# A change to a kernel

A Trainium2 kernel in raw Bass. Each change is traced through the code before it is run; then its result is given, and at the end why.

## The inputs

From the reference program:

~~~python
kernel_name = 'mk_gnn_resnorm_d2_gnn_r32_81ebd7'
~~~

The reference program's inputs, by name, type and shape:

~~~text
x: float32 [3125, 256]
src: int32 [53125]
dst: int32 [53125]
edge_attr_64: float32 [53125, 64]
edge_weight: float32 [53125]
L0_gnn_W1: float32 [256, 256]
L0_gnn_b1: float32 [256]
L0_gnn_W2: float32 [256, 256]
L0_gnn_b2: float32 [256]
L1_gnn_eps: float32 []
L1_gnn_ee_w1: float32 [64, 256]
L1_gnn_ee_b1: float32 [256]
L1_gnn_ee_w2: float32 [256, 256]
L1_gnn_ee_b2: float32 [256]
L1_gnn_w1: float32 [256, 1024]
L1_gnn_b1: float32 [1024]
L1_gnn_g1: float32 [1024]
L1_gnn_be1: float32 [1024]
L1_gnn_w2: float32 [1024, 1024]
L1_gnn_b2: float32 [1024]
L1_gnn_g2: float32 [1024]
L1_gnn_be2: float32 [1024]
L1_gnn_w3: float32 [1024, 256]
L1_gnn_b3: float32 [256]
L1_gnn_bn_g: float32 [256]
L1_gnn_bn_b: float32 [256]
~~~

## The kernel

This version passes the check below. Parts that the changes do not touch are left out, as marked.

~~~python
from contextlib import ExitStack
import concourse.bass as bass
from concourse import mybir
F32 = mybir.dt.float32
F32R = mybir.dt.float32r
I32 = mybir.dt.int32
ALU = mybir.AluOpType
ACT = mybir.ActivationFunctionType
AX_X = mybir.AxisListType.X
N, E, D, ED, H = 3125, 53125, 256, 64, 1024
P = 128
BLOCKS = -(-N // P)
TILES = E // N
LAST_ROWS = N - (BLOCKS - 1) * P
LAST_TILES = -(-E // P) - (BLOCKS - 1) * TILES
ROWS_PADDED = BLOCKS * P
EDGES_PADDED = BLOCKS * TILES * P
EDGES = [1, 4]
# ... lines 19 to 24 stand in the diff
ENDING = 3
CHUNKS = [(0, 6), (6, 6), (12, 5)]
KD = D // 128
KH = H // 128
ROWS, LOW = 33, 32
LN_EPS = 1e-5
NORM_EPS = 1e-12
SLOPE = 0.2
SUMS = 10
def wait(eng, sem, value):
    if isinstance(value, int) and value <= 0:
        return
    eng.wait_ge(sem, value)
class Near:
# ... lines 39 to 41 left out
        self.steps = [(-1, TILES - edge, edge), (0, 0, 4)] + [(0, j, m) for j, m in PAIRS[2:]] + [(1, 0, edge)]
        self.slot = [0]
        for _, _, m in self.steps:
            self.slot.append(self.slot[-1] + m)
    def fills(self, p, j):
        early = j < LAST_TILES or j >= TILES - self.edge
        return p + 1 if early else p
    def row_free(self, p, k):
        if p == 0:
            return 0
        if k < 2:
# ... lines 53 to 59 stand in the diff
        if k < 2:
            return SUMS * (q - 1) + 2
        if PAIRS[k][0] + PAIRS[k][1] <= TILES - self.edge:
            return SUMS * (q - 1) + k + 1
        return SUMS * q + 1
OH_SLOTS = TILES + 2 * EDGES[-1]
OH_GROUPS = [(0, 0), (1, 1), (2, 3), (4, 5), (6, 8), (9, 9)]
# ... lines 67 to 81 left out
        ins = dve.tensor_scalar(out_[:, i, :], lanes, which[:, i:i + 1], None, ALU.is_equal)
# ... lines 83 to 88 left out
    first = 1 if isinstance(b, int) and b == 0 else 0
    last = LAST_PAIRS if is_last(b) else SUMS
    return [c for c in range(first, last)]
def exists(b):
    return not isinstance(b, int) or 0 <= b < BLOCKS
# ... lines 94 to 101 left out
def sum_steps_at(p):
    first = 1 if isinstance(p, int) and p == 1 else 0
    last = LAST_PAIRS if isinstance(p, int) and p == 0 else SUMS
    return [c for c in range(first, last)]
def sum_inc_at(p, c):
    if isinstance(p, int) and p == 1 and c == 1:
        return 2
    if isinstance(p, int) and p == 0 and c == LAST_PAIRS - 1:
        return SUMS - c
    return 1
def gnn_program(nc, x, xT, src, dst, weight, attrT, w1T, w2T, bias01, bias02, eps_in, ee_w1, ee_b1row, ee_b1,
                ee_w2, ee_b2, m_w1, m_b1, m_g1, m_be1, m_w2, m_b2, m_g2, m_be2, m_w3, m_b3, bn_g, bn_b,
# ... lines 114 to 120 stand in the diff
        def psum(name, shape, ctx):
            return ctx.enter_context(nc.psum_tensor(name, shape, F32))
        def sem(name, ctx=keep):
            return ctx.enter_context(nc.semaphore(name))
        dst_f = sb("dst_f", [P, BLOCKS, TILES], F32)
        rel = sb("rel", [P, BLOCKS, TILES], F32)
        lane = sb("lane", [P, 3 * P], F32)
# ... lines 128 to 133 stand in the diff
        with ExitStack() as ca:
            def sa(name, shape, dt):
                return sb(name, shape, dt, ca)
            def ma(name):
                return sem(name)
            oh = sb("oh", [P, OH_SLOTS, P], F32R)
# ... lines 140 to 151 left out
            bad = sa("bad", [P, len(EDGES), BLOCKS, TILES], F32)
            w_sb = sa("w_sb", [P, BLOCKS * TILES], F32)
            idx = [sa(f"idx{c}", [P, m], I32) for c, (_, m) in enumerate(CHUNKS)]
            bad_sum = sa("bad_sum", [P, len(EDGES)], F32)
# ... lines 156 to 166 stand in the diff
            ones0 = sa("ones0", [128, P], F32R)
            eb1 = sa("eb1", [P, D], F32)
# ... lines 169 to 175 left out
            s_r = sa("s_r", [P, 2 * D], F32)
# ... lines 177 to 212 left out
            s_ready = ma("s_ready")
# ... lines 214 to 216 left out
            edge_dense = ma("edge_dense")
            dd = ma("dd")
            da = ma("da")
            dd_end = [ma(f"dd_end{n}") for n in range(ENDING)]
# ... lines 221 to 226 stand in the diff
            N_CONST = 16 * 14
            def ending(b):
                return isinstance(b, int) and b >= BLOCKS - ENDING
# ... lines 230 to 233 left out
            def after(eng, counter, b, n):
                made, at = counter(b)
                if exists(b):
                    wait(eng, made, at + n)
# ... lines 238 to 245 left out
            def rows(ap, b):
                return ap[bass.ds(b * P, P), :]
        with ExitStack() as cb:
# ... lines 249 to 259 left out
            w2_low = s2("w2_low", [128, KH, H], F32R)
            w3_low = s2("w3_low", [128, KH, D], F32R)
            w1_high = s2("w1_high", [128, KD, H], F32R)
            a1 = s2("a1", [128, 2, KH, P], F32R)
            ident_r = s2("ident_r", [P, P], F32R)
            place(raw_base + 8 * 4 * D)
            w3_high = s2("w3_high", [128, KH, D], F32R)
            a2 = s2("a2", [128, 2, KH, P], F32R)
# ... lines 268 to 278 stand in the diff
            hbx = s2("hbx", [P, D], F32)
            x1f = s2("x1f", [P, D], F32)
# ... lines 281 to 312 left out
            z_done = [m2(f"z_done{n}") for n in range(2)]
# ... lines 314 to 318 left out
            a_ready = [m2(f"a_ready{n}") for n in range(2)]
            y_done = m2("y_done")
            fin = m2("fin")
# ... lines 322 to 328 stand in the diff
            FIN = 11
            X1_READ = 7
            pieces = [(w1_raw[:, k, :], w1_high[:, k, :], w1_low[:, k, :]) for k in range(KD)]
# ... lines 332 to 344 stand in the diff
        @block.sync
        def _(sp):
            def load_attr(n, c):
                j, m = CHUNKS[c]
                sp.nop(nofuse=True)
                sp.dma_start(attr[0:ED, j * P:(j + m) * P],
                             attrT[:, bass.ds((n * TILES + j) * P, m * P)]).then_inc(attr_in[c], 16)
            sp.dma_start(dst_i[:, :, :].rearrange("p b j -> p (b j)"), dst).then_inc(edges_in, 16)
            sp.dma_start(src_all[:, :], src).then_inc(src_in, 16)
            sp.dma_start(w_sb[:, :], weight).then_inc(weight_in, 16)
            sp.dma_start(we1[0:ED, :], ee_w1).then_inc(we1_in, 16)
            sp.dma_start(we1[ED:ED + 1, :], ee_b1row).then_inc(we1_in, 16)
# ... lines 357 to 413 left out
            def second_stage():
                def load_hb(p, b):
                    wait(sp, h_ready, p)
                    sp.nop(nofuse=True)
                    sp.dma_start(hbx[:, :], rows(hbase_dram, b)).then_inc(hb_in, 16)
                def load_x1(p, b):
                    wait(sp, fin, FIN * (p - 1) + X1_READ)
                    sp.nop(nofuse=True)
                    sp.dma_start(x1f[:, :], rows(x1_dram, b)).then_inc(x1_in, 16)
                def store(p, b):
                    sp.wait_ge(fin, FIN * (p + 1))
                    sp.nop(nofuse=True)
                    if is_last(b):
# ... lines 427 to 435 stand in the diff
                    sp.wait_ge(hb_stored, 16 * BLOCKS)
                def iteration(i):
                    if exists(i + 1):
                        load_hb(i + 1, block_at(i + 1))
                    if exists(i - 1):
                        load_x1(i - 1, block_at(i - 1))
                    if exists(i - 2):
                        store(i - 2, block_at(i - 2))
                def near():
# ... lines 445 to 451 left out
                    sp.dma_start(hbx[:, :], rows(x1_dram, block_at(LAST))).then_inc(x1_last_in, 16)
                    load_x1(LAST - 1, block_at(LAST - 1))
# ... lines 454 to 459 stand in the diff
                        load_x1(b, b)
                        store(b, b)
                    general_block(0)
# ... lines 463 to 473 stand in the diff
                weights += [(load_w3, k) for k in range(2)]
# ... lines 475 to 489 left out
                load_xT(BLOCKS - 1)
# ... lines 491 to 496 stand in the diff
                store_hb(BLOCKS - 1, 0)
                second_near()
# ... lines 499 to 522 left out
        def _(pool):
# ... lines 524 to 582 left out
            def second_stage():
# ... lines 584 to 586 left out
                def gather_chunk(path, q, c):
# ... lines 588 to 590 left out
                    for j in range(j0, j0 + m):
                        if j % 2 == 0:
                            wait(pool, sum_done, path.slot_free(q, j // 2))
                            pool.nop(nofuse=True)
                        pool.indirect_dma_start(
                            out=grow[:, j, :].bitcast(F32), out_offset=None, in_=table_dram,
                            in_offset=bass.IndirectOffsetOnAxis(ap=idx2[c][:, j - j0:j - j0 + 1], axis=0),
                        ).then_inc(got[j], 16)
                def row_gather(path, p, b, j):
                    if path.row_free(p, j // 2) > 0:
                        pool.wait_ge(sum_done, path.row_free(p, j // 2))
                        pool.nop(nofuse=True)
                    pool.indirect_dma_start(
                        out=grow[:, j, :].bitcast(F32), out_offset=None, in_=table_dram,
# ... lines 605 to 618 stand in the diff
                    for j in range(path.edge):
                        row_gather(path, BLOCKS, last, j)
                def general_program():
                    pool.wait_ge(table_stored, 16 * BLOCKS)
                    pool.wait_ge(edge_dense, BLOCKS)
                    def general_block(b):
                        with pool.Fori(0, BLOCKS) as n:
                            q = b * BLOCKS + n
                            for c in range(3):
                                pool.wait_ge(sum_done, General.slot_free(q, (CHUNKS[c][0] + CHUNKS[c][1] - 1) // 2))
# ... lines 629 to 637 left out
        def _(pe):
# ... lines 639 to 653 left out
            def add_tile(bank, j, slot, start, stop):
                pe.matmul(ps_sum[bank][:, :], oh[:, slot, :], msg[:, j, 0, :], start=start, stop=False,
                          skip_group_check=True)
                return pe.matmul(ps_sum[bank][:, :], oh[:, slot, :], msg[:, j, 1, :], start=False, stop=stop,
                                 skip_group_check=True)
# ... lines 659 to 749 left out
            def general_program():
# ... lines 751 to 754 left out
                def general_block(b):
# ... lines 756 to 760 left out
                    with pe.Fori(0, BLOCKS) as n:
                        q = b * BLOCKS + n
                        for k, (j0, m) in enumerate(PAIRS):
                            edge_layer(q, k, NP)
                            pe.wait_ge(oh_ready, NP * q + k + 1)
                            pe.wait_ge(message, NP * (q + 1) + k + 1)
                            for j in range(j0, j0 + m):
                                mm = add_tile(0, j, j, False, False)
                            mm.then_inc(summed, 1)
                    turn(b)
                    for part in range(3 * KD):
                        products(b, part)
                general_block(0)
# ... lines 774 to 794 stand in the diff
                    for bank in [ps_z[layer][:, n, :] for layer in range(2) for n in range(2)] + [ps_y[:, :]]:
                        for half in range(2):
                            mm = pe.matmul(bank[:, half * D:(half + 1) * D], zero2[:, :], zrow[:, :], start=half == 0,
                                           stop=half == 1, skip_group_check=True)
                    mm.then_inc(banks_written, 1)
                def add_tile(j, slot, start, stop):
                    pe.matmul(ps_s[:, 0:D], oh[:, slot, :], grow[:, j, 0:D], start=start, stop=False,
# ... lines 802 to 819 stand in the diff
                def turn_h(path, b):
                    pe.wait_ge(h_ready, b + 1)
                    wait(pe, relu_out[0 if path.skewed else 1], 2 * b)
                    for k in range(KD):
                        mm = pe.transpose(ps_tr[:, 0, k * P:(k + 1) * P], h[:, k * 128:(k + 1) * 128], ident[:, :])
                    mm.then_inc(h_turned, 1)
                def three(acc, left, right, stop):
                    for a, b in ((0, 0), (0, 1), (1, 0)):
                        mm = pe.matmul(acc, left[a], right[b], start=False, stop=stop and a == 1,
                                       skip_group_check=True)
                    return mm
                def layer1(b, n):
# ... lines 832 to 838 left out
                    mm.then_inc(z_done[0], 1)
                def layer2(b, n, first=0, end=KH):
                    if first == 0:
                        pe.wait_ge(z_open[1][n], b + 1)
                    cols = slice(n * 512, (n + 1) * 512)
                    for k in range(first, end):
                        if n == 0 and k % 4 == 0:
                            pe.wait_ge(a_ready[0], 2 * b + k // 4 + 1)
                        mm = three(z_of(1, b)[:, n, :], [a1[:, a, k, :] for a in range(2)],
# ... lines 848 to 853 stand in the diff
                    pe.wait_ge(a_ready[1], 2 * b + half + 1)
                    for k in range(half * KH // 2, (half + 1) * KH // 2):
                        mm = three(ps_y[:, 0:D], [a2[:, a, k, :] for a in range(2)],
                                   [w[:, k, :] for w in (w3_high, w3_low)], k == KH - 1)
                    if half == 1:
                        mm.then_inc(y_done, 1)
                def turn_z(path, layer, b, half, free=None):
                    if free:
                        pe.wait_ge(relu_out[free[0]], 2 * free[1] + half + 1)
                    elif layer == 0:
                        pe.wait_ge(hT_ready, b + 1)
                        wait(pe, relu_out[1], 2 * (b - 1) + half + 1)
# ... lines 866 to 870 left out
                    for c in range(4):
                        k = 4 * half + c
# ... lines 873 to 897 stand in the diff
                    layer1(i, 0)
                    layer1(i, 1)
                    sums(path, i + 1, 0, 2)
                    turn_z(path, 1, i - 1, 0)
                    turn_z(path, 1, i - 1, 1)
                    sums(path, i + 1, 2, LATE_SUM)
                    turn_z(path, 0, i, 0)
# ... lines 905 to 910 stand in the diff
                    layer2(i - 1, 0)
                    turn_h(path, i)
                    layer2(i - 1, 1)
                    sums(path, i + 1, 0, SPLIT_SUM)
# ... lines 915 to 924 left out
                def last_blocks(path):
# ... lines 926 to 940 left out
                        turn_z(path, 1, LAST, half, (1, LAST - 1))
# ... lines 942 to 955 stand in the diff
                        iteration(path, i)
                    iteration(path, LAST - 1)
                    last_blocks(path)
                def general_program():
                    enter((dd, DD * BLOCKS))
                    pe.wait_ge(w_ready, N_SPLIT)
                    pe.matmul(ps_s[:, 0:D], zero2[:, :], zrow[:, :], start=True, stop=True,
                              skip_group_check=True).then_inc(sum_done, NP)
                    def general_block(b):
                        wait(pe, h_ready, b)
# ... lines 966 to 999 left out
        def _(act):
# ... lines 1001 to 1005 left out
            def weight_highs(first, end):
                for whole, high_part, _ in pieces[first:end]:
                    act.activation(high_part, whole, ACT.Copy).then_inc(w_high, 1)
# ... lines 1009 to 1033 left out
            def deviation(b):
                after(act, dd_of, b, 6)
                act.activation(st[:, 5:6], st[:, 4:5], ACT.Sqrt, bias=ln_eps[:, :]).then_inc(da_of(b)[0], 1)
# ... lines 1037 to 1054 left out
            def near_program(path):
# ... lines 1056 to 1069 left out
                act.wait_ge(w_in, 16 * (KD + KH + 2))
                act.wait_ge(edge_net, NP * last + LAST_PAIRS)
# ... lines 1072 to 1075 left out
                norm(last)
                weight_highs(0, 1)
# ... lines 1078 to 1084 stand in the diff
                        for k in range(NP):
                            highs(General, b * BLOCKS + n, n, k)
# ... lines 1087 to 1094 left out
            def second_stage():
                def enter():
# ... lines 1097 to 1108 stand in the diff
                    act.activation(ps_z[layer][:, n, :], bias[:, at:at + 512], ACT.Copy)\
                       .then_inc(z_open[layer][n], 1)
                def open_y(b):
                    wait(act, fin, FIN * (b - 1) + 1)
                    act.activation(ps_y[:, 0:D], bias[:, 2 * H:2 * H + D], ACT.Copy).then_inc(y_open, 1)
                def h_high(b):
                    act.wait_ge(h_turned, b + 1)
                    wait(act, z_done[0], 2 * b)
                    act.activation(hT[:, 0, :], ps_tr[:, 0, 0:KD * P], ACT.Copy).then_inc(hT_high, 1)
                def deviation(layer, b):
                    act.wait_ge(ln[layer], LN * b + 3)
                    act.activation(mv[layer][:, 2:3], mv[layer][:, 1:2], ACT.Sqrt, bias=ln_eps[:, :])\
                       .then_inc(std[layer], 1)
                def normalize(layer, b, free=None):
                    act.wait_ge(ln[layer], LN * (b + 1))
                    if free:
                        act.wait_ge(turned2[free[0]], 2 * (free[1] + 1))
                    elif layer == 0:
                        wait(act, turned2[1], 2 * b)
                    else:
                        act.wait_ge(turned2[0], 2 * (b + 1))
                    act.activation(zn[:, 0:512], z_of(layer, b)[:, 0, :], ACT.Identity,
                                   bias=mv[layer][:, 4:5], scale=mv[layer][:, 3:4]).then_inc(zn_ready[layer][0], 1)
                def relu(layer, b, half):
                    gg, bb = ((g1, be1), (g2, be2))[layer]
                    if half == 0:
                        wait(act, a_ready[layer], 2 * b)
                    act.wait_ge(turned2[layer], 2 * b + half + 1)
                    for c in range(4):
                        k = 4 * half + c
                        ins = act.activation(aF[layer][:, k, :], ps_tr[:, half, c * P:(c + 1) * P], ACT.Relu,
                                             bias=bb[:, k:k + 1], scale=gg[:, k:k + 1])
                    ins.then_inc(relu_out[layer], 1)
# ... lines 1142 to 1193 left out
                def last_blocks():
# ... lines 1195 to 1211 left out
                    relu(1, LAST, 0)
                    relu(1, LAST, 1)
                    finish_std(LAST - 1, 0)
# ... lines 1215 to 1223 stand in the diff
                        iteration(i)
                    iteration(LAST - 1)
# ... lines 1226 to 1257 left out
        def _(dve):
# ... lines 1259 to 1392 left out
            def near_block(path, b, bank, places=range(NP)):
# ... lines 1394 to 1398 left out
                for s in places:
# ... lines 1400 to 1414 left out
                    if has_pair(q, k):
                        dve.wait_ge(high, NP * q + k + 1)
# ... lines 1417 to 1422 left out
                        fill(s, place)
# ... lines 1424 to 1429 stand in the diff
                        low_neighbour(0, j)
                    low_edge(k)
                near_oh(path, 0, 1)
# ... lines 1433 to 1438 stand in the diff
                near_block(path, before, 1, range(NP - 1))
                def messages(k):
                    dve.wait_ge(high, NP * last + k + 1)
# ... lines 1442 to 1454 left out
                messages(3)
# ... lines 1456 to 1461 stand in the diff
                tails(last, 1, 2)
# ... lines 1463 to 1466 left out
            def general_program():
                constants()
                dve.memset(bad[0:1, 0:1, 0:1, 0:1], 0.0).then_inc(message, NP)
# ... lines 1470 to 1490 left out
            def second_stage():
                def enter():
                    dve.memset(zero2[:, :], 0.0).then_inc(prep2, 1)
                    dve.memset(zrow[:, :], 0.0).then_inc(prep2, 1)
                    dve.tensor_copy(ident_r[:, :], ident[:, :]).then_inc(prep2, 1)
                def weight_lows(first, end):
                    for n in range(first, end):
                        whole, high_part, low_part = pieces[n]
# ... lines 1499 to 1512 stand in the diff
                    steps = [c for c in range(OH_GROUPS[group][0], OH_GROUPS[group][1] + 1) if c in sum_steps_at(p)]
                    if not steps:
                        return
                    wait(dve, sum_done, SUMS * (p - 1) + steps[-1] + 1)
                    span, j0, _ = path.steps[steps[0]]
                    m = sum(path.steps[c][2] for c in steps)
                    equal(dve, oh[:, path.slot[steps[0]]:path.slot[steps[0]] + m, :],
                          lane[:, (1 - span) * P:(2 - span) * P], rel2[:, tile_cols(block_at(p) + span, j0, m)], m)\
                        .then_inc(oh2_ready, sum(sum_inc_at(p, c) for c in steps))
                def take_h(b, steps, loaded):
                    dve.wait_ge(sum_done, steps)
                    wait(dve, hb_in, 16 * loaded)
                    wait(dve, h_turned, b)
                    base_rows = hb[LAST % 2] if isinstance(loaded, int) and loaded == 0 else hbx
                    dve.tensor_tensor(h[:, :], ps_s[:, 0:D], base_rows[:, :], ALU.add).then_inc(h_ready, 1)
                def h_low(b):
                    dve.wait_ge(hT_high, b + 1)
                    dve.tensor_tensor(hT[:, 1, :], ps_tr[:, 0, 0:KD * P], hT[:, 0, :].bitcast(F32), ALU.subtract)\
                       .then_inc(hT_ready, 1)
                def stats(layer, b, n):
                    dve.wait_ge(z_done[layer], 2 * b + n + 1)
                    dve.bn_stats(bs[layer][:, n, :], z_of(layer, b)[:, n, :]).then_inc(ln[layer], 1)
# ... lines 1535 to 1545 left out
                def normalize(layer, b, free=None):
                    if free:
                        dve.wait_ge(turned2[free[0]], 2 * (free[1] + 1))
                    elif layer == 0:
                        wait(dve, turned2[1], 2 * b)
                    else:
                        dve.wait_ge(turned2[0], 2 * (b + 1))
                    m = mv[layer]
                    dve.tensor_scalar(zn[:, 512:H], z_of(layer, b)[:, 1, :], m[:, 0:1], m[:, 3:4], ALU.subtract,
                                      ALU.mult).then_inc(zn_ready[layer][1], 1)
# ... lines 1556 to 1591 left out
                def finish3(b):
                    dve.wait_ge(fstd, 2 * b + 2)
                    step(b, 10, dve.reciprocal(fm[:, 7:8], fm[:, 3:4]))
# ... lines 1595 to 1613 stand in the diff
                    if exists(i - 2):
# ... lines 1615 to 1659 left out
                def scalars(layer, b):
                    aggregate(mv[layer][:, 0:2], bs[layer][:, :, :], ln[layer], LN * b + 2)
                    norm_scalars(layer, b)
                def last_blocks():
# ... lines 1664 to 1685 left out
                    split(1, LAST, 1)
                    finish2(LAST - 1)
                    finish3(LAST - 1)
# ... lines 1689 to 1700 stand in the diff
                        iteration(path, i)
                    iteration(path, LAST - 1)
                    last_blocks()
                def general_program():
                    enter()
                    weight_lows(0, N_SPLIT)
                    dve.wait_ge(consts2, 96)
                    dve.tensor_scalar(dst_f[:, :, :], dst_f[:, :, :], float(ROWS_PADDED), None, ALU.add).then_inc(rebased, 1)
# ... lines 1709 to 1787 left out
~~~

## The check

Each version is built for the chip and then run in the instruction-level simulator with its race detector on. The run must end, and the outputs must be finite and agree with the reference within bounds. A version can fail by a data race, a semaphore race, a deadlock, NaN or inf, wrong values, a read of memory that it has not written, or a refusal by the build. The simulator fills memory that was never written with NaN and refuses most reads of bytes that still belong to an earlier tile.

## Change 1, to the kernel above

~~~diff
--- before.py
+++ after.py
@@ -19,6 +19,8 @@
 PAIRS = [(0, 2), (2, 2), (4, 2), (6, 2), (8, 2), (10, 2), (12, 2), (14, 2), (16, 1)]
 NP = len(PAIRS)
 LAST_PAIRS = LAST_TILES // 2
+ABSENT = (BLOCKS - 2) * P
+ZERO_ROW = ROWS_PADDED
 assert LAST_TILES % 2 == 0
 LEAD = 3
 AHEAD = 4
@@ -53,7 +55,7 @@
             return SUMS * (p - 1) + 2
         if PAIRS[k][0] + PAIRS[k][1] <= TILES - self.edge:
             return 0 if p == 1 and k >= LAST_PAIRS else SUMS * (p - 1) + k + 1
-        return 1 if p == 1 else SUMS * p + 1
+        return SUMS if p == 1 else SUMS * p + 1
     def slot_free(self, q, k):
         if isinstance(q, int) and q == 0:
             return 0
@@ -114,7 +116,7 @@
                 ident_in, out):
     x1_dram = nc.dram_tensor("x1_dram", (ROWS_PADDED, D), F32).ap()
     hbase_dram = nc.dram_tensor("hbase_dram", (ROWS_PADDED, D), F32).ap()
-    table_dram = nc.dram_tensor("table_dram", (ROWS_PADDED, 2 * D), F32).ap()
+    table_dram = nc.dram_tensor("table_dram", (ROWS_PADDED + 1, 2 * D), F32).ap()
     with ExitStack() as keep:
         def sb(name, shape, dt, ctx=keep):
             return ctx.enter_context(nc.sbuf_tensor(name, shape, dt))
@@ -128,6 +130,10 @@
         level = sb("level", [1, 1], I32)
         src_all = sb("src_all", [P, BLOCKS * TILES], I32)
         ident = sb("ident", [P, P], F32)
+        early_src = sb("early_src", [P, LAST_TILES], F32)
+        early_far = sb("early_far", [P, LAST_TILES], F32)
+        early_gap = sb("early_gap", [P, LAST_TILES], F32)
+        early_idx = sb("early_idx", [P, LAST_TILES], I32)
         w_in = sem("w_in")
         eps_t = sb("eps_t", [P, 1], F32)
         ln_eps = sb("ln_eps", [P, 1], F32)
@@ -156,11 +162,12 @@
             holds = sa("holds", [1, len(EDGES)], F32)
             ones_c = sa("ones_c", [P, 1], F32)
             zero_oh = sa("zero_oh", [P, P], F32)
+            b0_raw = sa("b0_raw", [ROWS, 2, D], F32)
+            we1 = sa("we1", [ED + 1, D], F32)
+            early_end = nc.sbuf_base
             w1T_sb = sa("w1T_sb", [128, KD, D], F32)
             w2T_sb = sa("w2T_sb", [128, KD, D], F32)
-            we1 = sa("we1", [ED + 1, D], F32)
             we2 = sa("we2", [128, KD, D], F32)
-            b0_raw = sa("b0_raw", [ROWS, 2, D], F32)
             b0_sum = sa("b0_sum", [ROWS, D], F32)
             bias0 = sa("bias0", [128, D], F32R)
             lane_ones = sa("lane_ones", [128, P], F32)
@@ -221,6 +228,9 @@
             da_end = [ma(f"da_end{n}") for n in range(ENDING)]
             x1_stored, hb_stored = ma("x1_stored"), ma("hb_stored")
             table_stored = ma("table_stored")
+            zero_made, zero_stored = ma("zero_made"), ma("zero_stored")
+            early_ready, source_ready = ma("early_ready"), ma("source_ready")
+            counted, counts_copied = ma("counted"), ma("counts_copied")
             DD = 12
             DA = 5
             X_READ, TABLE_MADE, HB_MADE = 4, 10, 12
@@ -268,11 +278,13 @@
             aF = [s2(f"aF{n}", [128, KH, P], F32) for n in range(2)]
             zn = s2("zn", [P, H], F32)
             hT = s2("hT", [128, 2, KD * P], F32R)
+            source_oh, counts = w3_high, hT[:, 1, :]
             bias = s2("bias", [P, 2 * H + D], F32)
             bng, bnb = s2("bng", [P, D], F32), s2("bnb", [P, D], F32)
             place(msg_base + 8 * 16 * D)
             w2_high = s2("w2_high", [128, KH, H], F32R)
             place(msg_base + 16 * 16 * D)
+            assert nc.sbuf_base + LAST_TILES * 8 * D <= early_end
             grow = s2("grow", [P, TILES, 2 * D], F32R)
             zero2 = s2("zero2", [P, P], F32)
             zrow = s2("zrow", [P, D], F32)
@@ -322,7 +334,7 @@
             fstd = m2("fstd")
             out_stored = m2("out_stored")
             SPLIT_SUM = 3
-            LATE = 1
+            LATE = 2
             LATE_SUM = 6
             LAST_SUM = SUMS - 1
             LN = 5
@@ -332,13 +344,30 @@
             pieces += [(w2_raw[:, k, :], w2_high[:, k, :], w2_low[:, k, :]) for k in range(KH)]
             pieces += [tuple(w[:, k:k + KH // 2, :] for w in (w3_raw, w3_high, w3_low)) for k in (0, KH // 2)]
             N_SPLIT = len(pieces)
-            COPIES = [6, 9, 11, 12]
-            assert COPIES[-1] == N_SPLIT
+            HALVES = 2 * N_SPLIT
+            LAYER_1, LAYER_2 = 2 * KD, 2 * (KD + KH)
+            assert HALVES == LAYER_2 + 4
             def flat(part, half):
                 if len(part.shape) == 3:
                     part = part.rearrange("p a b -> p (a b)")
                 return part[:, half * 512:(half + 1) * 512]
             LAST = BLOCKS - 1
+            def half_bank(m):
+                if m < 2:
+                    return ps_z[0][:, m, :]
+                if m < 14:
+                    return (ps_z[1][:, 0, :], ps_z[1][:, 1, :], ps_y[:, :], ps_tr[:, 1, :])[(m - 2) % 4]
+                if m < LAYER_2:
+                    return (ps_z[1][:, 0, :], ps_z[1][:, 1, :], ps_y[:, :])[(m - 14) % 3]
+                return (ps_y[:, :], ps_z[0][:, 0, :], ps_z[0][:, 1, :], ps_y[:, :])[m - LAYER_2]
+            def half_bank_free(m):
+                if m < 6:
+                    return 0
+                if m < 17:
+                    return m - 3
+                if m < LAYER_2:
+                    return m - 2
+                return (LAYER_2, 0, 0, LAYER_2 + 1)[m - LAYER_2]
             def z_of(layer, p):
                 return ps_z[0] if layer == 1 and isinstance(p, int) and p == LAST else ps_z[layer]
         block = keep.enter_context(nc.Block())
@@ -427,9 +456,10 @@
                         sp.dma_start(out[b * P:N, :], res[0:LAST_ROWS, :]).then_inc(out_stored, 16)
                     else:
                         sp.dma_start(rows(out, b), res[:, :]).then_inc(out_stored, 16)
-                def enter():
+                def load_biases():
                     for source, at, width in ((m_b1, 0, H), (m_b2, H, H), (m_b3, 2 * H, D)):
                         sp.dma_start(bias[:, at:at + width], source).then_inc(bias_in, 16)
+                def enter():
                     for tile, source in ((g1, m_g1), (be1, m_be1), (g2, m_g2), (be2, m_be2), (bng, bn_g), (bnb, bn_b)):
                         sp.dma_start(tile[:, :], source).then_inc(consts2, 16)
                     sp.wait_ge(x1_stored, 16 * BLOCKS)
@@ -454,6 +484,7 @@
                     for p in range(LAST - 2, BLOCKS):
                         store(p, block_at(p))
                 def general():
+                    load_biases()
                     enter()
                     def general_block(b):
                         load_hb(b, b)
@@ -463,11 +494,15 @@
                     with sp.Fori(1, BLOCKS - 1) as b:
                         general_block(b)
                     general_block(BLOCKS - 1)
-                return near, general
-            second_near, second_general = second_stage()
+                return load_biases, near, general
+            load_biases, second_near, second_general = second_stage()
             with sp.If(lvl > 0):
                 load_xs(0)
                 load_xT(0)
+                sp.wait_ge(zero_made, 1)
+                for b in range(BLOCKS - 2, BLOCKS):
+                    sp.dma_start(rows(table_dram, b), s_r[:, :]).then_inc(zero_stored, 16)
+                sp.dma_start(table_dram[ZERO_ROW:ZERO_ROW + 1, :], s_r[0:1, :]).then_inc(zero_stored, 16)
                 for c in range(3):
                     load_near_attr(1, c)
                 weights = [(load_w2, k) for k in range(KH)] + [(load_w1, k) for k in range(KD)]
@@ -491,6 +526,8 @@
                 store_table(BLOCKS - 3, 0)
                 load_xr(BLOCKS - 1)
                 store_hb(BLOCKS - 3, 0)
+                sp.wait_ge(s_ready, BLOCKS)
+                load_biases()
                 store_table(BLOCKS - 2, 1)
                 store_table(BLOCKS - 1, 0)
                 store_hb(BLOCKS - 2, 1)
@@ -605,14 +642,46 @@
                         in_offset=bass.IndirectOffsetOnAxis(
                             ap=src_all[:, b * TILES + j:b * TILES + j + 1], axis=0),
                     ).then_inc(got[j], 16)
+                def early_sources(first):
+                    pool.tensor_copy(early_src[:, :], src_all[:, first:first + LAST_TILES]).then_inc(early_ready, 1)
+                    pool.wait_ge(early_ready, 1)
+                    pool.tensor_scalar(early_far[:, :], early_src[:, :], float(ABSENT), None, ALU.is_ge)\
+                        .then_inc(early_ready, 1)
+                    pool.tensor_scalar(early_gap[:, :], early_src[:, :], -1.0, float(ZERO_ROW), ALU.mult, ALU.add)\
+                        .then_inc(early_ready, 1)
+                    pool.wait_ge(early_ready, 3)
+                    pool.tensor_tensor(early_far[:, :], early_far[:, :], early_gap[:, :], ALU.mult)\
+                        .then_inc(early_ready, 1)
+                    pool.wait_ge(early_ready, 4)
+                    pool.tensor_tensor(early_far[:, :], early_far[:, :], early_src[:, :], ALU.add)\
+                        .then_inc(early_ready, 1)
+                    pool.wait_ge(early_ready, 5)
+                    pool.tensor_copy(early_idx[:, :], early_far[:, :]).then_inc(early_ready, 1)
+                    pool.tensor_scalar(early_src[:, :], early_src[:, :], float(-ABSENT), None, ALU.add)\
+                        .then_inc(early_ready, 1)
+                    pool.wait_ge(early_ready, 7)
+                    pool.wait_ge(message, NP * LAST)
+                    for j in range(LAST_TILES):
+                        ins = pool.tensor_scalar(source_oh[:, j, :], lane[:, P:3 * P], early_src[:, j:j + 1], None,
+                                                 ALU.is_equal)
+                    ins.then_inc(source_ready, 1)
+                def early_gathers():
+                    pool.wait_ge(s_ready, BLOCKS)
+                    pool.wait_ge(zero_stored, 48)
+                    pool.wait_ge(table_stored, 16 * (BLOCKS - 2))
+                    for j in range(LAST_TILES):
+                        pool.indirect_dma_start(
+                            out=grow[:, j, :].bitcast(F32), out_offset=None, in_=table_dram,
+                            in_offset=bass.IndirectOffsetOnAxis(ap=early_idx[:, j:j + 1], axis=0),
+                        ).then_inc(got[j], 16)
                 def near_program(path):
+                    last = BLOCKS - 1
+                    early_sources(last * TILES)
+                    early_gathers()
                     pool.wait_ge(table_stored, 16 * BLOCKS)
                     pool.wait_ge(edge_dense, BLOCKS)
-                    last = BLOCKS - 1
                     for j in range(TILES - path.edge, TILES):
                         row_gather(path, 0, last - 1, j)
-                    for j in range(LAST_TILES):
-                        row_gather(path, 0, last, j)
                     for p in range(1, BLOCKS):
                         for j in range(TILES):
                             row_gather(path, p, block_at(p), j)
@@ -774,21 +843,30 @@
                 with pe.Fori(1, BLOCKS) as b:
                     general_block(b)
             def second_stage():
-                def near_enter():
-                    pe.wait_ge(dd_end[-1], DD)
-                    pe.wait_ge(prep2, 3)
-                    for half in range(2):
-                        mm = pe.matmul(ps_y[:, half * D:(half + 1) * D], zero2[:, :], zrow[:, :], start=half == 0,
-                                       stop=half == 1, skip_group_check=True)
-                    mm.then_inc(banks_written, 1)
+                def count_sources(path):
+                    pe.wait_ge(source_ready, 1)
+                    for n in range(2):
+                        for c in range(1, LAST_PAIRS):
+                            _, j0, m = path.steps[c]
+                            for j in range(j0, j0 + m):
+                                mm = pe.matmul(ps_sum[1][:, n * P:(n + 1) * P], source_oh[:, j, n * P:(n + 1) * P],
+                                               oh[:, path.slot[c] + j - j0, :], start=j == 0, stop=j == LAST_TILES - 1,
+                                               skip_group_check=True)
+                    mm.then_inc(counted, 1)
+                def add_absent():
+                    pe.wait_ge(dd_end[-2], TABLE_MADE)
+                    pe.wait_ge(dd_end[-1], TABLE_MADE)
+                    for n in range(2):
+                        for part in range(2):
+                            pe.matmul(ps_s[:, 0:D], counts[:, n * P:(n + 1) * P],
+                                      table[(LAST - 1 + n) % 2][:, part, :], start=False, stop=False,
+                                      skip_group_check=True)
                 def copy_highs(first, end):
-                    for n in range(first, end):
-                        pe.wait_ge(w_high, n + 1)
-                        wait(pe, w_ready, n - 1)
-                        for half in range(2):
-                            mm = pe.matmul(ps_z[n % 2][:, half, :], ident_r[:, :], flat(pieces[n][1], half),
-                                           start=True, stop=True, skip_group_check=True)
-                        mm.then_inc(w_copied, 1)
+                    for m in range(first, end):
+                        pe.wait_ge(w_high, m // 2 + 1)
+                        wait(pe, w_ready, half_bank_free(m))
+                        pe.matmul(half_bank(m), ident_r[:, :], flat(pieces[m // 2][1], m % 2), start=True, stop=True,
+                                  skip_group_check=True).then_inc(w_copied, 1)
                 def enter(made):
                     pe.wait_ge(*made)
                     pe.wait_ge(prep2, 3)
@@ -802,18 +880,25 @@
                               skip_group_check=True)
                     return pe.matmul(ps_s[:, 0:D], oh[:, slot, :], grow[:, j, D:2 * D], start=False, stop=stop,
                                      skip_group_check=True)
+                def first_step(path, c):
+                    _, j0, m = path.steps[c]
+                    for j in range(j0, j0 + m):
+                        pe.wait_ge(got[j], 16)
+                        mm = add_tile(j, path.slot[c] + j - j0, c == 1 and j == j0, c == 0 and j == j0 + m - 1)
+                    if c == 1:
+                        mm.then_inc(sum_done, 2)
+                    elif c > 1:
+                        mm.then_inc(sum_done, 1)
+                    else:
+                        mm.then_inc(sum_done, SUMS - LAST_PAIRS)
                 def near_step(path, p, c):
                     span, j0, m = path.steps[c]
                     first, last = sum_steps_at(p)[0], sum_steps_at(p)[-1]
                     if c == first:
                         wait(pe, h_ready, p)
-                    if not isinstance(p, int) or p > 0:
-                        pe.wait_ge(oh2_ready, SUMS * (p - 1) + c + 1)
+                    pe.wait_ge(oh2_ready, SUMS * (p - 1) + c + 1)
                     for j in range(j0, j0 + m):
-                        if isinstance(p, int) and p == 0:
-                            pe.wait_ge(got[j], 16)
-                        else:
-                            pe.wait_ge(got[j], 16 * path.fills(p + span, j))
+                        pe.wait_ge(got[j], 16 * path.fills(p + span, j))
                         mm = add_tile(j, path.slot[c] + j - j0, c == first and j == j0,
                                       c == last and j == j0 + m - 1)
                     mm.then_inc(sum_done, sum_inc_at(p, c))
@@ -848,6 +933,21 @@
                                    [w[:, k, cols] for w in (w2_high, w2_low)], k == KH - 1)
                     if end == KH:
                         mm.then_inc(z_done[1], 1)
+                def layer2_with(b, n, w):
+                    cols = slice(n * 512, (n + 1) * 512)
+                    if w is w2_high:
+                        pe.wait_ge(z_open[1][n], b + 1)
+                        for k in range(KH):
+                            if k % 4 == 0:
+                                pe.wait_ge(a_ready[0], 2 * b + k // 4 + 1)
+                            for a in range(2):
+                                pe.matmul(ps_z[1][:, n, :], a1[:, a, k, :], w[:, k, cols], start=False, stop=False,
+                                          skip_group_check=True)
+                    else:
+                        for k in range(KH):
+                            mm = pe.matmul(ps_z[1][:, n, :], a1[:, 0, k, :], w[:, k, cols], start=False,
+                                           stop=k == KH - 1, skip_group_check=True)
+                        mm.then_inc(z_done[1], 1)
                 def layer3(b, half):
                     if half == 0:
                         pe.wait_ge(y_open, b + 1)
@@ -873,25 +973,47 @@
                         mm = pe.transpose(ps_tr[:, half, c * P:(c + 1) * P], zn[:, k * 128:(k + 1) * 128],
                                           ident[:, :])
                     mm.then_inc(turned2[layer], 1)
-                def starts(i):
-                    return isinstance(i, int) and i == 0
                 def is_late(i):
                     return isinstance(i, int) and 0 < i <= LATE
                 def sums(path, p, first, end):
                     for c in sum_steps_at(p):
                         if first <= c < end:
                             near_step(path, p, c)
-                def first_iteration(path):
+                def first_block(path):
+                    count_sources(path)
+                    first_step(path, 1)
+                    pe.wait_ge(prep2, 3)
+                    pe.wait_ge(counts_copied, 1)
+                    copy_highs(0, 2)
+                    first_step(path, 2)
+                    pe.wait_ge(dd_end[-1], DD)
+                    copy_highs(2, 5)
+                    add_absent()
+                    first_step(path, 3)
+                    copy_highs(5, 8)
+                    first_step(path, 0)
                     turn_h(path, 0)
+                    copy_highs(8, 13)
+                    pe.wait_ge(w_ready, LAYER_1)
                     layer1(0, 0)
+                    copy_highs(13, 14)
                     layer1(0, 1)
-                    sums(path, 1, 0, SPLIT_SUM)
+                    copy_highs(14, 17)
                     turn_z(path, 0, 0, 0)
                     turn_z(path, 0, 0, 1)
-                    sums(path, 1, SPLIT_SUM, LATE_SUM)
+                    copy_highs(17, 19)
+                    layer2_with(0, 0, w2_high)
+                    sums(path, 1, 0, 2)
+                    copy_highs(19, 23)
+                    pe.wait_ge(w_ready, LAYER_2)
+                    layer2_with(0, 0, w2_low)
+                    sums(path, 1, 2, SPLIT_SUM)
+                    copy_highs(23, HALVES)
+                    sums(path, 1, SPLIT_SUM, SUMS)
                 def late_iteration(path, i):
-                    layer2(i - 1, 0)
-                    sums(path, i, LATE_SUM, SUMS)
+                    if i > 1:
+                        layer2(i - 1, 0)
+                        sums(path, i, LATE_SUM, SUMS)
                     layer2(i - 1, 1, 0, KH // 2)
                     turn_h(path, i)
                     layer2(i - 1, 1, KH // 2, KH)
@@ -905,6 +1027,8 @@
                     turn_z(path, 0, i, 1)
                     if not is_late(i + 1):
                         sums(path, i + 1, LATE_SUM, SUMS)
+                    if i == 1:
+                        pe.wait_ge(w_ready, HALVES)
                     layer3(i - 1, 0)
                     layer3(i - 1, 1)
                 def iteration(path, i):
@@ -942,14 +1066,7 @@
                     layer3(LAST, 0)
                     layer3(LAST, 1)
                 def near_program(path):
-                    near_enter()
-                    copied = 0
-                    for c, end in zip(sum_steps_at(0), COPIES):
-                        copy_highs(copied, end)
-                        copied = end
-                        near_step(path, 0, c)
-                    pe.wait_ge(w_ready, N_SPLIT)
-                    first_iteration(path)
+                    first_block(path)
                     for i in range(1, LATE + 1):
                         late_iteration(path, i)
                     with pe.Fori(LATE + 1, BLOCKS - 2) as i:
@@ -1078,7 +1195,9 @@
                 deviation(last)
                 weight_highs(1, 2)
                 table_high(last, 0)
-                weight_highs(2, N_SPLIT)
+                act.wait_ge(counted, 1)
+                act.activation(counts, ps_sum[1][:, 0:2 * P], ACT.Copy).then_inc(counts_copied, 1)
+                weight_highs(2, 6)
             def general_program():
                 def general_block(b):
                     with act.Fori(0, BLOCKS) as n:
@@ -1097,12 +1216,6 @@
                     act.wait_ge(bias_in, 48)
                     act.wait_ge(banks_written, 1)
                     act.wait_ge(consts2, 96)
-                def near_enter():
-                    enter()
-                    for layer in range(2):
-                        act.wait_ge(w_ready, N_SPLIT - 1 + layer)
-                        for n in range(2):
-                            open_z(layer, 0, n)
                 def open_z(layer, b, n):
                     wait(act, zn_ready[layer][n], b)
                     at = layer * H + n * 512
@@ -1215,9 +1328,27 @@
                     finish_std(LAST - 1, 1)
                     finish_std(LAST, 0)
                     finish_std(LAST, 1)
+                def first_block():
+                    act.wait_ge(bias_in, 48)
+                    act.wait_ge(w_ready, 2)
+                    open_z(0, 0, 0)
+                    open_z(0, 0, 1)
+                    weight_highs(6, 8)
+                    h_high(0)
+                    weight_highs(8, N_SPLIT)
+                    act.wait_ge(consts2, 96)
+                    deviation(0, 0)
+                    normalize(0, 0)
+                    relu(0, 0, 0)
+                    relu(0, 0, 1)
+                    act.wait_ge(w_ready, LAYER_2)
+                    open_z(1, 0, 0)
+                    open_z(1, 0, 1)
+                    act.wait_ge(w_ready, HALVES)
+                    open_z(0, 1, 0)
+                    open_z(0, 1, 1)
                 def near_program(path):
-                    near_enter()
-                    iteration(0)
+                    first_block()
                     for i in range(1, LATE + 1):
                         late_iteration(i)
                     with act.Fori(LATE + 1, BLOCKS - 2) as i:
@@ -1424,6 +1555,7 @@
                     if s == 1 and exists(b - 1):
                         take_s(b - 1, SUMS * b, 1 - bank)
             def near_program(path):
+                dve.memset(s_r[:, :], 0.0).then_inc(zero_made, 1)
                 for k in range(LEAD):
                     dve.wait_ge(high, k + 1)
                     for j in range(PAIRS[k][0], PAIRS[k][0] + PAIRS[k][1]):
@@ -1433,6 +1565,7 @@
                 near_oh(path, 0, 2)
                 near_block(path, 0, 0)
                 constants()
+                dve.wait_ge(zero_stored, 48)
                 for b in range(1, BLOCKS - 2):
                     near_block(path, b, b % 2)
                 before, last = BLOCKS - 2, BLOCKS - 1
@@ -1456,6 +1589,7 @@
                 tails(before - 1, 10, 11)
                 tails(before, 1, 2)
                 take_s(last, SUMS * BLOCKS, 0)
+                dve.tensor_copy(ident_r[:, :], ident[:, :]).then_inc(prep2, 3)
                 tails(before, 2, 7)
                 tails(before - 1, 11, DD + 1)
                 tails(before, 7, 10)
@@ -1499,14 +1633,10 @@
                         dve.wait_ge(w_high, n + 1)
                         dve.tensor_tensor(low_part, whole, high_part.bitcast(F32), ALU.subtract).then_inc(w_ready, 1)
                 def weight_lows_from_copies(first, end):
-                    for n in range(first, end):
-                        whole, _, low_part = pieces[n]
-                        dve.wait_ge(w_copied, n + 1)
-                        if len(whole.shape) == 3:
-                            whole = whole.rearrange("p a b -> p (a b)")
-                            low_part = low_part.rearrange("p a b -> p (a b)")
-                        dve.tensor_tensor(low_part, whole, ps_z[n % 2][:, :, :].rearrange("p a b -> p (a b)"),
-                                          ALU.subtract).then_inc(w_ready, 1)
+                    for m in range(first, end):
+                        whole, _, low_part = (flat(part, m % 2) for part in pieces[m // 2])
+                        dve.wait_ge(w_copied, m + 1)
+                        dve.tensor_tensor(low_part, whole, half_bank(m), ALU.subtract).then_inc(w_ready, 1)
                 rel2 = rel[:, :, :].rearrange("p b j -> p (b j)")
                 dst2 = dst_f[:, :, :].rearrange("p b j -> p (b j)")
                 def near_oh(path, p, group):
@@ -1595,19 +1725,15 @@
                     wait(dve, out_stored, 16 * b)
                     dve.tensor_scalar(res[:, :], v[:, :], fm[:, 4:5], fm[:, 7:8], ALU.subtract, ALU.mult)\
                        .then_inc(fin, 1)
-                def starts(i):
-                    return isinstance(i, int) and i == 0
                 def iteration(path, i):
                     if exists(i - 2):
                         finish1(i - 2)
-                    if starts(i):
-                        h_low(i)
                     if exists(i + 1) and exists(i):
                         for group in range(len(OH_GROUPS)):
                             near_oh(path, i + 1, group)
                     if exists(i - 2):
                         finish2(i - 2)
-                    if exists(i) and not starts(i):
+                    if exists(i):
                         h_low(i)
                     if exists(i - 1):
                         stats(1, i - 1, 0)
@@ -1689,12 +1815,30 @@
                     finish1(LAST)
                     finish2(LAST)
                     finish3(LAST)
+                def first_block(path):
+                    weight_lows_from_copies(0, 8)
+                    take_h(0, SUMS, 0)
+                    weight_lows_from_copies(8, 10)
+                    h_low(0)
+                    weight_lows_from_copies(10, 13)
+                    stats(0, 0, 0)
+                    weight_lows_from_copies(13, 14)
+                    stats(0, 0, 1)
+                    scalars(0, 0)
+                    normalize(0, 0)
+                    near_oh(path, 1, 0)
+                    near_oh(path, 1, 1)
+                    weight_lows_from_copies(14, 16)
+                    split(0, 0, 0)
+                    split(0, 0, 1)
+                    weight_lows_from_copies(16, LAYER_2)
+                    for group in range(2, len(OH_GROUPS)):
+                        near_oh(path, 1, group)
+                    weight_lows_from_copies(LAYER_2, HALVES)
+                    dve.wait_ge(consts2, 96)
+                    take_h(1, 2 * SUMS, 1)
                 def near_program(path):
-                    enter()
-                    weight_lows_from_copies(0, N_SPLIT)
-                    dve.wait_ge(consts2, 96)
-                    iteration(path, -1)
-                    iteration(path, 0)
+                    first_block(path)
                     for i in range(1, LATE + 1):
                         late_iteration(path, i)
                     with dve.Fori(LATE + 1, BLOCKS - 2) as i:
~~~

### Trace

1. The hunks in diff order.
 - Constants: `ABSENT`, `ZERO_ROW`; `row_free` returns `SUMS` for p == 1 on the edge tiles; `table_dram` gains one row.
 - SBUF: four small `early_*` tiles; `b0_raw` and `we1` move ahead of `w1T_sb`; `early_end` marks the point; `source_oh` and `counts` alias `w3_high` and `hT[:, 1, :]`.
 - Semaphores: `zero_made`, `zero_stored`, `early_ready`, `source_ready`, `counted`, `counts_copied`.
 - `LATE` becomes 2; the weight split works in half pieces with `half_bank` and `half_bank_free`.
 - SP: zero rows stored; biases loaded earlier.
 - Pool: `early_sources`, `early_gathers`.
 - PE: `count_sources`, `add_absent`, half copies, `first_step`, `layer2_with`, `first_block`, `late_iteration`.
 - ACT: counts copied, `weight_highs` split up, `first_block`.
 - DVE: memset of `s_r`, `ident_r` copy with `prep2` += 3, half lows, `first_block`.

2. Numbers. BLOCKS = 25, TILES = 17, LAST_TILES = 416 - 408 = 8, LAST_PAIRS = 4, ABSENT = 2944, ZERO_ROW = 3200. KD = 2 and KH = 8, so the pieces are 2 + 8 + 2 = 12, HALVES = 24, LAYER_1 = 4, LAYER_2 = 20, and the assertion 24 == 20 + 4 holds.

3. Pool index arithmetic. `early_far` is 1 for sources >= 2944, `early_gap` is 3200 - src, so product plus source gives 3200 or src. Is `early_src` overwritten while read? Its readers are the is_ge, the gap and the add, and the subtraction follows `early_ready` >= 5. The gathers follow >= 7. This closes. The Trainium skill's GPSIMD page says consecutive Pool instructions are no barrier between cores; each dependent pair here has a wait and stays on its own partitions.

4. Zero rows. `zero_made` precedes the three stores, 48 in all, and DVE waits 48 before block 1, whose `near_block` first calls `take_s(0, ...)`. `s_r` is safe. The gathers may overlap `store_table(23)` and `store_table(24)`, but the remapped indices never name rows 2944 to 3199. How a detector bounds an indirect read is not settled by printed lines.

5. `count_sources`: lhsT `source_oh` gives source rows, rhs `oh` gives destination columns, steps 1 to 3 cover 4 + 2 + 2 = 8 tiles. `add_absent` uses `counts` as lhsT, so the result is destination rows by D. Is `w3_high` overwritten before it is read? ACT waits `counted` >= 1 before `weight_highs(2, 6)` and later pieces. Closed.

6. `sum_done` for p = 0 is now 2, 3, 4, then 10 after step 0. `near_oh(path, 1, 1)` waits 2, group (2, 3) waits 4: both match the read slots. Edge rows for p = 1 wait 10, after step 0. Consistent.

7. Bank reuse in the half copies. m = 6 waits w_ready 3, and the bank's previous user is m = 2, so this is exact. m = 14 waits 11 (previous user 10), m = 16 waits 13 (previous user 12), m = 17 waits 15 (previous user 14), m = 19 waits 17 (previous user 16), m = 20 waits 20, m = 23 waits 21. Each releases its bank. All the copies use start=True over full 512 columns, so the written bits are set for the ACT-seeded banks, which the Trainium skill's PSUM page requires for later accumulation.

8. Early part of `first_block`. Copies 0 and 1 need `prep2` 3 and `counts_copied` 1; both come from DVE and ACT work that does not wait on these copies. ACT opens `z_open[0]` at w_ready 2. `layer1(0, 0)` follows w_ready 4. DVE takes h after `weight_lows_from_copies(0, 8)`; PE has issued copies 0 to 7 before `turn_h`. Copies 8 to 12 need w_ready up to 9, which DVE reaches after `weight_lows_from_copies(8, 10)`. Copies 13 to 16 need at most 13, available from the lows before `stats(0, 0, 0)`. No cycle so far.

9. Middle part. PE runs `turn_z(path, 0, 0, 0)` and `(…, 1)` after DVE and ACT normalise. DVE then does `weight_lows_from_copies(14, 16)`, which reaches w_ready 16, enough for `copy_highs(17, 19)` (15 and 16). PE has then issued copies 0 to 18, so `w_copied` is 19. ACT runs both relus, DVE both splits, so `a_ready[0]` reaches 2.

10. Next on PE: `layer2_with(0, 0, w2_high)`, whose first line is `pe.wait_ge(z_open[1][n], b + 1)`, that is z_open[1][0] >= 1. Who raises it? The removed `near_enter` used to call `open_z` for both layers. The new call in ACT's `first_block` is `act.wait_ge(w_ready, LAYER_2)` followed by `open_z(1, 0, 0)`. So ACT needs w_ready 20 first.

11. Can w_ready reach 20? DVE's `weight_lows_from_copies(16, LAYER_2)` handles m = 16, 17, 18, 19; m = 19 waits `dve.wait_ge(w_copied, m + 1)` = 20. The twentieth increment of `w_copied` is copy m = 19, issued by `copy_highs(19, 23)`. PE issues that only after `layer2_with(0, 0, w2_high)` and `sums(path, 1, 0, 2)`. `w_copied` stands at 19, w_ready stops at 19.

12. Is there another source? In the near program every `w_ready` increment printed is one per half from `weight_lows_from_copies`; `weight_lows` belongs to the general program. In ACT's `first_block`, `z_open[1][0]` is raised only inside `open_z`, and no earlier call for layer 1 stands there. Its earlier calls are for layer 0. PE's queue is in order for waits, so copy 19 cannot slip ahead.

13. The cycle is therefore PE waits on ACT (`z_open[1][0]`), ACT waits on DVE (`w_ready` 20), DVE waits on PE (`w_copied` 20). It depends on no timing. The range would only have closed had copy 19 stood before the layer 2 matmuls.

14. Remaining places, briefly. `late_iteration(1)` skips what `first_block` already did, and `take_h(1, 2 * SUMS, 1)` replaces the end of the old iteration 0. `open_z(0, 1, *)` waits w_ready 24, after m = 21 and 22 have been read from `ps_z[0]`. The mixed wait `table_stored` >= 368 and the DRAM overlap of step 4 stay possible concerns only, since the lines that order the table stores are left out.

15. Weighing: the three-way wait of step 13 is met on every schedule of the near program, while the concerns of step 14 are only possible. The forecast is that the run stops with PE, ACT and DVE waiting on each other in the first block of the second stage.

Verdict before the run: it deadlocks (chance of passing: 4 in 100).

### Result

The version deadlocked.

~~~text
DeadlockException: Deadlock detected!
simulate(): machine quiescent with 19 timeline(s) still parked — deadlock:
  core 0 I-12115: parked on SemWait { wait: SyncWait { sync_type: semaphore, id: 175, ant_name: Some("z_open1_0"), wait_mode: sem_ge_imm, wait_value: Some(1), wait_reg: None }, receive_overhead_ns: 12 }
  core 0 I-20281: parked on SemWait { wait: SyncWait { sync_type: semaphore, id: 171, ant_name: Some("w_ready"), wait_mode: sem_ge_imm, wait_value: Some(20), wait_reg: None }, receive_overhead_ns: 8 }
  core 0 I-26146: parked on SemWait { wait: SyncWait { sync_type: semaphore, id: 170, ant_name: Some("w_copied"), wait_mode: sem_ge_imm, wait_value: Some(20), wait_reg: None }, receive_overhead_ns: 7 }
[cut]
~~~

## Trying a fix

Step 13 found this cycle. PE is parked on `z_open1_0` >= 1, ACT on `w_ready` >= 20 and DVE on `w_copied` >= 20; the rest is cut. ACT's `LAYER_2` wait is one too high: `half_bank(19)` is `ps_y`, while `ps_z[1]` is last read for halves 17 and 18.

~~~diff
--- before.py
+++ after.py
@@ -1342,5 +1342,5 @@
                     relu(0, 0, 0)
                     relu(0, 0, 1)
-                    act.wait_ge(w_ready, LAYER_2)
+                    act.wait_ge(w_ready, LAYER_2 - 1)
                     open_z(1, 0, 0)
                     open_z(1, 0, 1)
~~~

`copy_highs(17, 19)` brings `w_copied` to 19, so DVE reaches `w_ready` 19 without copy 19. Both `ps_z[1]` banks have then been read and ACT can seed them; copy 19 writes only `ps_y`. PE still waits for 20 before using `w2_low`. The later copies and one-hot groups close by count. What remains is a fault the deadlock hid: the left-out late iterations under `LATE` 2, or the early gathers beside the table stores. A pass is likelier than not. Chance of passing: 74 in 100.

The patched version passed the check.

The pass confirms that the opening writes may follow 19 halves, and that `w_ready` then reaches 20 and 24; the patched version was not run on a chip. The patch cures the fault and gives up nothing: the banks' last scratch reads are still awaited, and copy 19 stays behind the first layer 2 matmuls. The fault that the forecast feared behind the deadlock did not show in this check.

## Why change 1 failed

The rule that decides the case is that a wait must not depend on an increment queued behind it on the same engine. It comes from the code and the message. Before the change PE issued every copy, and waited for `N_SPLIT` lows, ahead of its first layer matmul, so no copy stood behind an accumulation that ACT had yet to open. The waits are the program's own, so a chip would hang too (not run).

The trace in hindsight. The forecast was right, and for the real cause: steps 10 to 13 found the ring. One sentence is false: step 13 says the range would only have closed with copy 19 ahead of the layer 2 matmuls, but the patched version leaves copy 19 behind them and closes the ring by lowering ACT's wait by one. Rechecked: the bank reuse of step 7, the copy waits of steps 8 and 9, and the `sum_done` values 2, 3, 4, 10.

Step 12 counted only printed `w_ready` increments; the parked wait at 20 bears it out. Steps 4 and 14 left open the last two table stores beside the early gathers and the `table_stored` >= 368 wait. The patched version keeps those lines and passes the race detector, which settles them for the check only.

To carry over. When an accumulator's opening write is deferred until its bank is free of scratch use, check that the counter it waits for can be reached without any instruction queued behind the accumulation that needs that opening.
